# Shared two-column variance and reciprocal-root chain for both layer norms, output stage one step earlier, first-tile query bias taken from the cut rows, and adjusted Pool/Vector work splits

A Trainium2 kernel in raw Bass, reviewed for correctness before it was run.

## The reference

~~~python
import numpy as np
import jax
import jax.numpy as jnp
def _softmax(x, axis=-1):
    return jax.nn.softmax(x, axis=axis)
def _gelu(x):
    return jax.nn.gelu(x, approximate=True)
def _silu(x):
    return jax.nn.silu(x)
def _sigmoid(x):
    return jax.nn.sigmoid(x)
def _layernorm(x, axis=-1, eps=1e-05):
    m = jnp.mean(x, axis=axis, keepdims=True)
    v = jnp.var(x, axis=axis, keepdims=True)
    return (x - m) / jnp.sqrt(v + eps)
def _scatter_add(tgt, idx, src, axis=0):
    return tgt.at[idx].add(src)
def _segment_sum(src, seg, n):
    return jax.ops.segment_sum(src, seg, n)
kernel_name = 'mk_seq_postln_d1_jaxref_r4_fa5f1f'
def setup_inputs(seed: int=0):
    np.random.seed(seed)
    _w = jnp.asarray
    def _L0_attn_setup():
        import jax, jax.numpy as jnp
        import numpy as np
        D_MODEL = 256
        N_HEADS = 16
        D_LATENT = 64
        HEAD_DIM = D_MODEL // N_HEADS
        def apply_rope(x):
            B, T, H, D = x.shape
            inv_freq = 1.0 / 10000.0 ** (jnp.arange(0, D, 2, dtype=jnp.float32) / D)
            t = jnp.arange(T, dtype=jnp.float32)
            freqs = t[:, None] * inv_freq[None, :]
            sin_f = jnp.sin(freqs)[None, :, None, :]
            cos_f = jnp.cos(freqs)[None, :, None, :]
            x1, x2 = jnp.split(x, 2, axis=-1)
            return jnp.concatenate([x1 * cos_f - x2 * sin_f, x1 * sin_f + x2 * cos_f], axis=-1)
        key = jax.random.key(seed)
        ks = jax.random.split(key, 10)
        B, T = (4, 1024)
        s = lambda fan_in: 1.0 / np.sqrt(fan_in)
        return {'x': jax.random.normal(ks[0], (B, T, D_MODEL), dtype=jnp.float32), 'Wq': jax.random.normal(ks[1], (D_MODEL, D_MODEL), dtype=jnp.float32) * s(D_MODEL), 'bq': jnp.zeros((D_MODEL,), jnp.float32), 'Wdown': jax.random.normal(ks[2], (D_MODEL, D_LATENT), dtype=jnp.float32) * s(D_MODEL), 'bdown': jnp.zeros((D_LATENT,), jnp.float32), 'Wup': jax.random.normal(ks[3], (D_LATENT, 2 * D_MODEL), dtype=jnp.float32) * s(D_LATENT), 'bup': jnp.zeros((2 * D_MODEL,), jnp.float32), 'Wout': jax.random.normal(ks[4], (D_MODEL, D_MODEL), dtype=jnp.float32) * s(D_MODEL), 'bout': jnp.zeros((D_MODEL,), jnp.float32)}
    _L0_attn_in = _L0_attn_setup()
    def _L0_ffn_setup():
        import jax, jax.numpy as jnp
        import numpy as np
        CAPACITY_FACTOR = 0.5
        key = jax.random.key(seed)
        ks = jax.random.split(key, 5)
        B, S, D, F = (4, 1024, 256, 1024)
        scale_in = 1.0 / np.sqrt(D)
        scale_ff = 1.0 / np.sqrt(F)
        return {'hidden_states': jax.random.normal(ks[0], (B, S, D), dtype=jnp.float32), 'w_router': jax.random.normal(ks[1], (D,), dtype=jnp.float32) * scale_in, 'W1': jax.random.normal(ks[2], (D, F), dtype=jnp.float32) * scale_in, 'b1': jnp.zeros((F,), dtype=jnp.float32), 'W2': jax.random.normal(ks[3], (F, D), dtype=jnp.float32) * scale_ff, 'b2': jnp.zeros((D,), dtype=jnp.float32)}
    _L0_ffn_in = _L0_ffn_setup()
    _d = {'L0_attn_x': _L0_attn_in['x'], 'L0_attn_Wq': _L0_attn_in['Wq'], 'L0_attn_bq': _L0_attn_in['bq'], 'L0_attn_Wdown': _L0_attn_in['Wdown'], 'L0_attn_bdown': _L0_attn_in['bdown'], 'L0_attn_Wup': _L0_attn_in['Wup'], 'L0_attn_bup': _L0_attn_in['bup'], 'L0_attn_Wout': _L0_attn_in['Wout'], 'L0_attn_bout': _L0_attn_in['bout'], 'L0_ffn_w_router': _L0_ffn_in['w_router'], 'L0_ffn_W1': _L0_ffn_in['W1'], 'L0_ffn_b1': _L0_ffn_in['b1'], 'L0_ffn_W2': _L0_ffn_in['W2'], 'L0_ffn_b2': _L0_ffn_in['b2']}
    _x0 = _d['L0_attn_x']
    _d['L0_attn_x'] = jax.random.normal(jax.random.fold_in(jax.random.key(seed), 1), (8, 1024, 256), dtype=_x0.dtype)
    del _x0
    return _d
def reference(L0_attn_x, L0_attn_Wq, L0_attn_bq, L0_attn_Wdown, L0_attn_bdown, L0_attn_Wup, L0_attn_bup, L0_attn_Wout, L0_attn_bout, L0_ffn_w_router, L0_ffn_W1, L0_ffn_b1, L0_ffn_W2, L0_ffn_b2):
    def _L0_attn_ref(x, Wq, bq, Wdown, bdown, Wup, bup, Wout, bout):
        import jax, jax.numpy as jnp
        import numpy as np
        D_MODEL = 256
        N_HEADS = 16
        D_LATENT = 64
        HEAD_DIM = D_MODEL // N_HEADS
        def apply_rope(x):
            B, T, H, D = x.shape
            inv_freq = 1.0 / 10000.0 ** (jnp.arange(0, D, 2, dtype=jnp.float32) / D)
            t = jnp.arange(T, dtype=jnp.float32)
            freqs = t[:, None] * inv_freq[None, :]
            sin_f = jnp.sin(freqs)[None, :, None, :]
            cos_f = jnp.cos(freqs)[None, :, None, :]
            x1, x2 = jnp.split(x, 2, axis=-1)
            return jnp.concatenate([x1 * cos_f - x2 * sin_f, x1 * sin_f + x2 * cos_f], axis=-1)
        B, T, D = x.shape
        H, Dh = (N_HEADS, HEAD_DIM)
        q = x @ Wq + bq
        kv_latent = x @ Wdown + bdown
        kv = kv_latent @ Wup + bup
        q = q.reshape(B, T, H, Dh)
        kv = kv.reshape(B, T, H, 2 * Dh)
        k, v = jnp.split(kv, 2, axis=-1)
        q = apply_rope(q)
        k = apply_rope(k)
        att = jnp.einsum('bthd,btgd->bthg', q, k) / jnp.sqrt(jnp.float32(Dh))
        att = jax.nn.softmax(att, axis=-1)
        out = jnp.einsum('bthg,btgd->bthd', att, v)
        out = out.reshape(B, T, D)
        return out @ Wout + bout
    def _L0_ffn_ref(hidden_states, w_router, W1, b1, W2, b2):
        import jax, jax.numpy as jnp
        import numpy as np
        CAPACITY_FACTOR = 0.5
        B, S, D = hidden_states.shape
        k = int(S * CAPACITY_FACTOR)
        scores = jnp.einsum('bsd,d->bs', hidden_states, w_router)
        top_scores, top_idx = jax.lax.top_k(scores, k)
        weights = jax.nn.sigmoid(top_scores)
        selected = jnp.take_along_axis(hidden_states, top_idx[:, :, None], axis=1)
        h = jax.nn.gelu(jnp.einsum('bkd,df->bkf', selected, W1) + b1)
        processed = jnp.einsum('bkf,fd->bkd', h, W2) + b2
        update = weights[:, :, None] * processed
        def scatter_one(xb, ib, ub):
            return xb.at[ib].add(ub)
        output = jax.vmap(scatter_one)(hidden_states, top_idx, update)
        return output
    x = L0_attn_x
    x = _layernorm(x + _L0_attn_ref(x, L0_attn_Wq, L0_attn_bq, L0_attn_Wdown, L0_attn_bdown, L0_attn_Wup, L0_attn_bup, L0_attn_Wout, L0_attn_bout), axis=-1)
    x = _layernorm(x + _L0_ffn_ref(x, L0_ffn_w_router, L0_ffn_W1, L0_ffn_b1, L0_ffn_W2, L0_ffn_b2), axis=-1)
    return x
_drawn_inputs = setup_inputs
def setup_inputs(seed=0):
    import zlib
    import numpy as np
    out = dict(_drawn_inputs(seed))
    spreads = {'L0_attn_bq': (0.0, 0.1),
     'L0_attn_bdown': (0.0, 0.1),
     'L0_attn_bup': (0.0, 0.1),
     'L0_attn_bout': (0.0, 0.1),
     'L0_ffn_b1': (0.0, 0.517),
     'L0_ffn_b2': (0.0, 0.354)}
    factors = {}
    for name, (base, spread) in spreads.items():
        noise = np.random.default_rng([zlib.crc32(name.encode()), seed]).standard_normal(out[name].shape)
        drawn = base * np.exp(spread * noise) if base else spread * noise
        out[name] = jnp.asarray(drawn.astype(out[name].dtype))
    for name, factor in factors.items():
        out[name] = (out[name] * factor).astype(out[name].dtype)
    return out
~~~

## The kernel before

This version passed the check below.

Parts that the change does not touch are left out, as marked.

~~~python
from contextlib import ExitStack
import concourse.bass as bass
from concourse import mybir
F32 = mybir.dt.float32
BF16 = mybir.dt.bfloat16
U32 = mybir.dt.uint32
ALU = mybir.AluOpType
ACT = mybir.ActivationFunctionType
AX = mybir.AxisListType
P = 128
EPS = 1e-5
def build_layer(nc, xT, x, Wq, Wdown, bdown, Wup, Wout, biases, w_router, W1, b1, W2, out,
                x1_dram, score_dram, chosen_dram, proc_dram):
    N, D = out.shape
    H, DH = 16, D // 16
    L = Wdown.shape[1]
    F = W1.shape[1]
    S = 1024
    B = N // S
    TB = S // P
    K = S // 2
    SB_ = K // P
    KD = D // P
    FT = F // P
    PAIRS = H * H * DH
    ZROW = B * K
    TILES = B * TB
    QH_POOL = (11, 10, 6, 6, 9, 9, 11, 12)
    PG_POOL = (11, 10, 7, 7, 10, 9, 12, 11)
    SCALE = float(DH) ** -0.5
    with ExitStack() as ctx:
        def sb(name, shape, dt=F32):
            return ctx.enter_context(nc.sbuf_tensor(name, shape, dt))
        def ps(name):
            return ctx.enter_context(nc.psum_tensor(name, [P, 512], F32))
        def sem(name):
            return ctx.enter_context(nc.semaphore(name))
        wq_sb = sb("wq_sb", [P, KD, D])
# ... lines 39 to 45 left out
        router_sb = sb("router_sb", [P, D])
        bias_sb = sb("bias_sb", [1, 3 * D])
        bias_rest = sb("bias_rest", [1, 3 * D])
        bias_cut = sb("bias_cut", [1, 3, 3 * D], BF16)
        bias_parts = sb("bias_parts", [3, 3 * D], BF16)
        ones_parts = sb("ones_parts", [3, P], BF16)
        ones_col = sb("ones_col", [P, 1], BF16)
        ident = sb("ident", [P, P])
        after = sb("after", [P, P])
        minus_half = sb("minus_half", [P, 1])
        zero_rows = sb("zero_rows", [P, 4 * D])
        xT_sb = sb("xT_sb", [P, 4, KD, P])
        x_sb = sb("x_sb", [P, 4, D])
        latT_sb = sb("latT_sb", [L + 1, P])
        q_sb = sb("q_sb", [P, 2, D])
        kv_sb = sb("kv_sb", [P, 4, 2 * D])
        qk_prod = sb("qk_prod", [P, 2, PAIRS])
        logits = sb("logits", [P, 2, H * H])
        neg_max = sb("neg_max", [P, 2, H])
        expo = sb("expo", [P, H * H])
        row_sum = sb("row_sum", [P, H])
        row_inv = sb("row_inv", [P, H])
        probs = sb("probs", [P, 2, H * H])
        pv_prod = sb("pv_prod", [P, 2, PAIRS])
        oT_sb = sb("oT_sb", [P, KD, P])
        resid = sb("resid", [P, D])
        total = sb("total", [P, 1])
        neg_mean = sb("neg_mean", [P, 1])
        square_junk = sb("square_junk", [P, D])
        square_sum = sb("square_sum", [P, 1])
        var_eps = sb("var_eps", [P, 1])
        rstd = sb("rstd", [P, 1])
        x1_sb = sb("x1_sb", [P, 4, D])
        score_junk = sb("score_junk", [P, D])
        score_new = sb("score_new", [P, TB])
        score_old = sb("score_old", [P, TB])
        score_row = sb("score_row", [P, S])
        beats = sb("beats", [P, TB, S], BF16)
        ties = sb("ties", [P, TB, P], BF16)
        rank_f = sb("rank_f", [P, TB])
        rank_u = sb("rank_u", [P, TB], U32)
# ... lines 87 to 96 left out
        hidT = sb("hidT", [P, FT, K])
        proc_sb = sb("proc_sb", [P, 2, D])
        x1_back = sb("x1_back", [P, 2, D])
        upd = sb("upd", [P, 2, D])
        upd_gated = sb("upd_gated", [P, D])
        z_sb = sb("z_sb", [P, 4, D])
        z_total = sb("z_total", [P, 1])
        z_neg_mean = sb("z_neg_mean", [P, 4])
        z_square_junk = sb("z_square_junk", [P, D])
        z_square_sum = sb("z_square_sum", [P, 1])
        z_var_eps = sb("z_var_eps", [P, 4])
        z_rstd = sb("z_rstd", [P, 4])
        out_sb = sb("out_sb", [P, 2, D])
        psQ, psKV, psO0, psO1, psW, psF0, psF1, psR = [ps(n) for n in
            ("psQ", "psKV", "psO0", "psO1", "psW", "psF0", "psF1", "psR")]
        psO = [psO0, psO1]
        psF = [psF0, psF1]
        proj_loaded, rest_loaded, parts_loaded = sem("proj_loaded"), sem("rest_loaded"), sem("parts_loaded")
        xT_loaded = [sem(f"xT_loaded{i}") for i in range(4)]
        x_loaded = [sem(f"x_loaded{i}") for i in range(4)]
        x1_stored = [sem(f"x1_stored{i}") for i in range(4)]
# ... lines 118 to 121 left out
        x1_back_loaded = [sem(f"x1_back_loaded{i}") for i in range(2)]
        out_stored = [sem(f"out_stored{i}") for i in range(2)]
        upd_gathered = [sem(f"upd_gathered{i}") for i in range(2)]
        passed = {"DVE": sem("dve_passed"), "Pool": sem("pool_passed"), "SP": sem("sp_passed")}
        pool_cleared, consts_ready, dve_consts = sem("pool_cleared"), sem("consts_ready"), sem("dve_consts")
        bias_step = sem("bias_step")
        lat_made, lat_copied = sem("lat_made"), sem("lat_copied")
        q_made, q_copied, kv_made, kv_copied = sem("q_made"), sem("q_copied"), sem("kv_made"), sem("kv_copied")
        qk_pool, qk_dve, logits_ready = sem("qk_pool"), sem("qk_dve"), sem("logits_ready")
        max_ready, exp_ready = sem("max_ready"), sem("exp_ready")
        inv_ready, probs_ready = sem("inv_ready"), sem("probs_ready")
        pv_pool, pv_dve, oT_made, oT_copied = sem("pv_pool"), sem("pv_dve"), sem("oT_made"), sem("oT_copied")
        attn_made, resid_ready, mean_ready = sem("attn_made"), sem("resid_ready"), sem("mean_ready")
        square_ready, var_ready, rstd_ready = sem("square_ready"), sem("var_ready"), sem("rstd_ready")
        x1_ready, score_ready = sem("x1_ready"), sem("score_ready")
        gated_ready, z_ready, zmean_ready = sem("gated_ready"), sem("z_ready"), sem("zmean_ready")
        zsquare_ready, zvar_ready, zrstd_ready = sem("zsquare_ready"), sem("zvar_ready"), sem("zrstd_ready")
        out_ready = sem("out_ready")
        score_kept, compared, ranked = sem("score_kept"), sem("compared"), sem("ranked")
        rank_added = sem("rank_added")
        rank_step, routed, gate_exped = sem("rank_step"), sem("routed"), sem("gate_exped")
        kept_route, last_route, last_gate, gate_summed = (sem("kept_route"), sem("last_route"), sem("last_gate"),
                                                          sem("gate_summed"))
        chosenT_made, chosenT_copied = sem("chosenT_made"), sem("chosenT_copied")
        hid_made, hid_ready, proc_made, proc_ready = sem("hid_made"), sem("hid_ready"), sem("proc_made"), sem("proc_ready")
        def wait(eng, s, value):
            if not (isinstance(value, int) and value <= 0):
                eng.wait_ge(s, value)
        def wait_alone(eng, s, value):
            wait(eng, s, value)
            if not isinstance(value, int):
                eng.sem_inc(passed[eng.engine.name], 1)
        N_PROJ, N_REST = 5, 6
        N_ZERO = 1 + 2 * B * K // S
        QK, SM, PV, SUM, OUT, NORM = 1, 2, 3, 4, 5, 6
        LAST = 3 * TB + 4
        FIRST = 5
        def late(t, lag):
            return (t - LAST - lag) % TB
        def late_uses(b, t, lag):
            return (b - 3) * (TB // 2) + (t - LAST % TB - lag) // 2 + 1
        def has(T, lag):
            return not isinstance(T, int) or 0 <= T - lag < TILES
        def batch(b, lag):
            return not isinstance(b, int) or 0 <= b - lag < B
        def program(eng, step):
            for b in range(FIRST):
# ... lines 169 to 186 left out
        def _(sp):
# ... lines 188 to 198 left out
            load_xT(1, 1)
            sp.wait_ge(bias_step, 5)
            for c in range(3):
                sp.dma_start(bias_parts[c:c + 1, :], bias_cut[:, c, :]).then_inc(parts_loaded, 16)
            sp.dma_start(wout_sb[:], Wout.rearrange("(a k) n -> k a n", a=KD)).then_inc(rest_loaded, 16)
            sp.dma_start(router_sb[:], w_router.broadcast_to([P, D])).then_inc(rest_loaded, 16)
# ... lines 205 to 211 left out
            def step(b, t):
                T = b * TB + t
                if has(T, 0):
                    load_xT(T + 2, t + 2)
                if has(T, OUT - 1):
                    i = T - OUT + 1
                    c = (t - OUT + 1) % 4
                    wait_alone(sp, resid_ready, i - 3)
                    sp.dma_start(x_sb[:, c, :], x[bass.ds(i * P, P), :]).then_inc(x_loaded[c], 16)
                if has(T, LAST):
                    f = T - LAST
                    wait_alone(sp, z_ready, f - 1)
                    sp.dma_start(x1_back[:, t % 2, :], x1_dram[bass.ds(f * P, P), :]
                                 ).then_inc(x1_back_loaded[t % 2], 16)
                if has(T, LAST + 4):
                    f = T - LAST - 4
                    u = late(t, 4) % 2
                    wait_alone(sp, out_ready, f + 1)
                    sp.dma_start(out[bass.ds(f * P, P), :], out_sb[:, u, :]).then_inc(out_stored[u], 16)
                if has(T, NORM):
                    i = T - NORM
                    c = (t - NORM) % 4
                    wait_alone(sp, x1_ready, i + 1)
                    sp.dma_start(x1_dram[bass.ds(i * P, P), :], x1_sb[:, c, :]).then_inc(x1_stored[c], 16)
                if batch(b, 1) and t == 5:
                    wait_alone(sp, score_kept, b)
                    sp.dma_start(score_dram.rearrange("a (t p) -> (a p) t", p=P), score_old[:],
# ... lines 239 to 241 left out
                    sp.dma_start(score_row[:], score_dram.broadcast_to([P, S])).then_inc(row_loaded, 16)
                if batch(b, 2) and t == 4:
                    wait_alone(sp, chosen_scattered, 16 * TB * (b - 1))
                    wait_alone(sp, chosenT_made, KD * (b - 2))
                    sp.dma_start(chosen_x[:], chosen_dram.rearrange("(s p) d -> p s d", p=P)
                                 ).then_inc(chosen_loaded, 16)
                if batch(b, 1) and t == 6:
                    for c in range(4):
                        wait_alone(sp, x1_stored[c], 16 * TB // 4 * b)
# ... lines 251 to 253 left out
                if batch(b, 3):
                    if t == 1 and isinstance(b, int) and b == 3:
                        sp.wait_ge(zero_stored, 16 * N_ZERO)
                    for s in slot_tiles(t):
                        n = (b - 3) * SB_ + s
                        wait_alone(sp, proc_ready, n + 1)
                        sp.dma_start(proc_dram[bass.ds(n * P, P), :], proc_sb[:, s % 2, :]
                                     ).then_inc(proc_stored[s % 2], 16)
                if isinstance(b, int) and b == 0 and t == 0:
                    sp.wait_ge(dve_consts, 1)
                    sp.dma_start(proc_dram[ZROW:ZROW + 1, :], zero_rows[0:1, 0:D]).then_inc(zero_stored, 16)
                    rows = S // 2
# ... lines 266 to 269 left out
            for c in range(2):
                sp.wait_ge(out_stored[c], 16 * TILES // 2)
                sp.wait_ge(proc_stored[c], 16 * B * SB_ // 2)
                sp.wait_ge(xT_loaded[c], 16 * (TILES // 4 + 1))
# ... lines 274 to 276 left out
        def _(pe):
            def bias_rows(acc, n):
                pe.matmul(acc[:, 0:D], ones_parts[:], bias_parts[:, n * D:(n + 1) * D], start=True, stop=False)
            def step(b, t):
                T = b * TB + t
                if has(T, 0):
                    c = t % 4
                    wait(pe, xT_loaded[c], 16 * (2 * b + t // 4 + 1))
                    wait(pe, kv_copied, T)
                    for a in range(KD):
                        mm = pe.matmul(psKV[0:L, 0:P], wdown_sb[:, a, :], xT_sb[:, c, a, :],
                                       start=(a == 0), stop=(a == KD - 1))
                    mm.then_inc(lat_made, 1)
                    if isinstance(T, int) and T == 0:
                        pe.wait_ge(parts_loaded, 48)
                    wait(pe, q_copied, T)
                    bias_rows(psQ, 0)
                    for a in range(KD):
                        mm = pe.matmul(psQ[:, 0:D], xT_sb[:, c, a, :], wq_sb[:, a, :],
                                       start=False, stop=(a == KD - 1))
                    mm.then_inc(q_made, 1)
                if has(T, 0):
                    wait(pe, lat_copied, T + 1)
                    pe.matmul(psKV[:], latT_sb[:], wup_sb[:], start=True, stop=True).then_inc(kv_made, 1)
                if has(T, SUM):
                    i = T - SUM
                    u = (t - SUM) % 2
                    wait(pe, oT_copied, i)
                    for g in range(H):
                        if g == 0:
                            wait(pe, pv_pool, i + 1)
                        if g == PG_POOL[t - 1]:
                            wait(pe, pv_dve, i + 1)
                        for a in range(KD):
                            mm = pe.matmul(psO[a][:, 0:P], pv_prod[:, u, g * D + a * P:g * D + (a + 1) * P], ident[:],
                                           start=(g == 0), stop=(g == H - 1), is_transpose=True)
                    mm.then_inc(oT_made, 1)
                if batch(b, 2) and t == 4:
                    wait(pe, chosen_loaded, 16 * (b - 1))
                    wait(pe, proc_ready, (b - 2) * SB_)
# ... lines 317 to 353 left out
                if batch(b, lag):
                    for j in tiles:
# ... lines 356 to 358 left out
                        for n in range(TB):
                            mm = pe.matmul(psR[:, n:n + 1], beats[:, j, n * P:(n + 1) * P], ones_col[:],
                                           start=(j == 0 and n == 0), stop=False, skip_group_check=True)
                        mm = pe.matmul(psR[:, j:j + 1], ties[:, j, :], ones_col[:],
                                       start=False, stop=(j == TB - 1), skip_group_check=True)
                        mm.then_inc(rank_added, 1)
            pe.wait_ge(proj_loaded, 16 * N_PROJ)
            pe.wait_ge(consts_ready, 1)
            pe.wait_ge(dve_consts, 1)
            program(pe, step)
        @block.scalar
        def _(act):
            def step(b, t):
                T = b * TB + t
                if has(T, LAST + 1):
                    f = T - LAST - 1
                    n = late(t, 1)
                    u = n % 2
                    wait(act, upd_gathered[u], 16 * late_uses(b, t, 1))
                    if n == 0:
                        wait(act, last_gate, b - 2)
                    wait(act, z_ready, f)
                    nc.scalar.activation(upd_gated[:], upd[:, u, :], ACT.Copy, scale=gate[2][:, n:n + 1]
                                         ).then_inc(gated_ready, 1)
                if has(T, LAST + 2):
                    f = T - LAST - 2
                    wait(act, z_ready, f + 1)
                    z = late(t, 2) % 4
                    wait(act, out_ready, f - 3)
                    nc.scalar.activation(z_neg_mean[:, z:z + 1], z_total[:], ACT.Copy, scale=-1.0 / D
                                         ).then_inc(zmean_ready, 1)
                    wait(act, zmean_ready, f + 1)
                    wait(act, zvar_ready, f)
                    wait(act, zsquare_ready, f)
                    nc.scalar.activation(z_square_junk[:], z_sb[:, z, :], ACT.Square, bias=z_neg_mean[:, z:z + 1],
                                         accum_out=z_square_sum[:]).then_inc(zsquare_ready, 1)
                if has(T, 0):
                    wait(act, lat_made, T + 1)
                    wait(act, kv_made, T)
                    nc.scalar.activation(latT_sb[0:L, :], psKV[0:L, 0:P], ACT.Identity, bias=bdown_sb[:]
                                         ).then_inc(lat_copied, 1)
                    wait(act, q_made, T + 1)
                    wait(act, qk_dve, T - 1)
                    wait(act, qk_pool, T - 1)
                    nc.scalar.activation(q_sb[:, t % 2, :], psQ[:, 0:D], ACT.Copy, scale=SCALE).then_inc(q_copied, 1)
                    wait(act, kv_made, T + 1)
                    wait(act, pv_dve, T - 3)
                    wait(act, pv_pool, T - 3)
                    nc.scalar.activation(kv_sb[:, t % 4, :], psKV[:], ACT.Copy).then_inc(kv_copied, 1)
                if has(T, OUT):
                    i = T - OUT
                    wait(act, resid_ready, i + 1)
                    wait(act, x1_ready, i)
                    nc.scalar.activation(neg_mean[:], total[:], ACT.Copy, scale=-1.0 / D).then_inc(mean_ready, 1)
                    wait(act, mean_ready, i + 1)
                    wait(act, var_ready, i)
                    wait(act, square_ready, i)
                    nc.scalar.activation(square_junk[:], resid[:], ACT.Square, bias=neg_mean[:],
                                         accum_out=square_sum[:]).then_inc(square_ready, 1)
                if batch(b, 1) and t == 6:
                    wait(act, score_kept, b)
                    wait(act, gate_summed, b - 1)
                    nc.scalar.activation(gate_exp[:], score_old[:], ACT.Exp, scale=-1.0).then_inc(gate_exped, 1)
                if has(T, SM):
                    i = T - SM
                    u = (t - SM) % 2
                    wait(act, max_ready, i + 1)
                    wait(act, probs_ready, i)
                    for h in range(H):
                        e = nc.scalar.activation(expo[:, h * H:(h + 1) * H], logits[:, u, h * H:(h + 1) * H], ACT.Exp,
                                                 bias=neg_max[:, u, h:h + 1], accum_out=row_sum[:, h:h + 1])
                    e.then_inc(exp_ready, 1)
                if has(T, SUM):
# ... lines 432 to 447 left out
                        wait(act, proc_made, (b - lag) * SB_)
                        nc.scalar.activation(hidT[:, f, :], psF[f % 2][:], ACT.Gelu_apprx_tanh,
                                             bias=b1_sb[:, f:f + 1]).then_inc(hid_ready, 1)
                if batch(b, 3):
                    for s in slot_tiles(t):
                        wait(act, proc_made, (b - 3) * SB_ + s + 1)
                        wait(act, proc_stored[s % 2], 16 * ((b - 3) * (SB_ // 2) + s // 2))
                        nc.scalar.activation(proc_sb[:, s % 2, :], psF[s % 2][:, 0:D], ACT.Copy).then_inc(proc_ready, 1)
            act.wait_ge(proj_loaded, 16 * N_PROJ)
            program(act, step)
        def heads(ap, h0, h1):
            return ap.rearrange("p (h d) -> p h d", h=H)[:, h0:h1, :].unsqueeze(2).broadcast_to([P, h1 - h0, H, DH])
        def qk_products(eng, t, h0, h1):
            u = t % 2
            keys = kv_sb[:, t % 4, :].rearrange("p (g e) -> p g e", g=H)[:, :, 0:DH]
            return eng.tensor_tensor(
                qk_prod[:, u, h0 * H * DH:h1 * H * DH].rearrange("p (h g d) -> p h g d", h=h1 - h0, g=H),
                heads(q_sb[:, u, :], h0, h1), keys.unsqueeze(1).broadcast_to([P, h1 - h0, H, DH]), ALU.mult)
        def pv_products(eng, t, g0, g1):
            u = t % 2
            weight = probs[:, u, :].rearrange("p (h g) -> p g h", h=H)[:, g0:g1, :]
            values = kv_sb[:, t % 4, :].rearrange("p (g e) -> p g e", g=H)[:, g0:g1, DH:2 * DH]
            return eng.tensor_tensor(
                pv_prod[:, u, g0 * H * DH:g1 * H * DH].rearrange("p (g h d) -> p g h d", g=g1 - g0, h=H),
                weight.unsqueeze(3).broadcast_to([P, g1 - g0, H, DH]),
                values.unsqueeze(2).broadcast_to([P, g1 - g0, H, DH]), ALU.mult)
        @block.gpsimd
        def _(pool):
# ... lines 476 to 479 left out
                               pattern=[[-1, P]], channel_multiplier=1).then_inc(pool_cleared, 1)
            pool.affine_select(out=after[:], in_=after[:], compare_op=ALU.is_gt, fill=0.0, base=0,
                               pattern=[[1, P]], channel_multiplier=-1).then_inc(pool_cleared, 1)
            pool.wait_ge(pool_cleared, 4)
            pool.memset(minus_half[:], -0.5).then_inc(consts_ready, 1)
            pool.wait_ge(dve_consts, 1)
            pool.wait_ge(consts_ready, 1)
            def step(b, t):
                T = b * TB + t
                if has(T, NORM):
                    i = T - NORM
                    wait(pool, var_ready, i + 1)
                    wait(pool, x1_ready, i)
                    pool.tensor_tensor(rstd[:], var_eps[:], minus_half[:], ALU.pow).then_inc(rstd_ready, 1)
                if has(T, LAST + 3):
                    f = T - LAST - 3
                    c = late(t, 3) % 4
                    wait(pool, zvar_ready, f + 1)
                    wait(pool, out_ready, f - 3)
                    pool.tensor_tensor(z_rstd[:, c:c + 1], z_var_eps[:, c:c + 1], minus_half[:], ALU.pow
                                       ).then_inc(zrstd_ready, 1)
                if has(T, QK):
                    i = T - QK
                    wait(pool, q_copied, i + 1)
                    wait(pool, kv_copied, i + 1)
                    wait(pool, logits_ready, 2 * (i - 1))
                    qk_products(pool, t - QK, 0, QH_POOL[t]).then_inc(qk_pool, 1)
                if has(T, LAST):
                    f = T - LAST
                    n = late(t, 0)
                    if n == 0:
                        for c in range(2):
# ... lines 512 to 518 left out
                if has(T, PV):
                    i = T - PV
                    wait(pool, probs_ready, i + 1)
                    wait(pool, oT_made, i - 1)
                    pv_products(pool, t - PV, 0, PG_POOL[t]).then_inc(pv_pool, 1)
                if batch(b, 2) and scattered_tiles(t):
                    if t == 2:
                        wait(pool, routed, b - 1)
                        wait(pool, batch_loaded, 16 * (b - 1))
                        wait_alone(pool, chosen_loaded, 16 * (b - 2))
                    for n in scattered_tiles(t):
                        pool.indirect_dma_start(chosen_dram, bass.IndirectOffsetOnAxis(rank_u[:, n:n + 1], 0),
                                                x1_batch[:, n, :], None, bounds_check=K - 1, oob_is_err=False
                                                ).then_inc(chosen_scattered, 16)
            program(pool, step)
        @block.vector
        def _(dve):
            dve.memset(latT_sb[L:L + 1, :], 1.0)
            dve.memset(ones_parts[:], 1.0)
            dve.memset(ones_col[:], 1.0)
            dve.memset(slot_base[:], float(-ZROW))
            dve.memset(zero_rows[:], 0.0).then_inc(dve_consts, 1)
            dve.wait_ge(proj_loaded, 16 * N_PROJ)
            dve.tensor_copy(bias_cut[:, 0, :], bias_sb[:]).then_inc(bias_step, 1)
            dve.wait_ge(bias_step, 1)
            dve.tensor_tensor(bias_rest[:], bias_sb[:], bias_cut[:, 0, :], ALU.subtract).then_inc(bias_step, 1)
            dve.wait_ge(bias_step, 2)
            dve.tensor_copy(bias_cut[:, 1, :], bias_rest[:]).then_inc(bias_step, 1)
            dve.wait_ge(bias_step, 3)
            dve.tensor_tensor(bias_rest[:], bias_rest[:], bias_cut[:, 1, :], ALU.subtract).then_inc(bias_step, 1)
            dve.wait_ge(bias_step, 4)
            dve.tensor_copy(bias_cut[:, 2, :], bias_rest[:]).then_inc(bias_step, 1)
            dve.wait_ge(consts_ready, 1)
            def reduce_logits(u, h0, h1):
                return dve.tensor_reduce(
                    logits[:, u, h0 * H:h1 * H],
                    qk_prod[:, u, h0 * H * DH:h1 * H * DH].rearrange("p (n d) -> p n d", d=DH), AX.X, ALU.add)
            def step(b, t):
                T = b * TB + t
                if batch(b, 3) and t == 4:
                    for c in range(2):
                        wait(dve, upd_gathered[c], (b - 3) * (16 * TB // 2))
                    wait(dve, kept_route, b - 2)
                    dve.tensor_copy(route[2][:], route[1][:]).then_inc(last_route, 1)
                if has(T, SM):
                    i = T - SM
                    wait(dve, exp_ready, i - 1)
                    wait(dve, qk_dve, i + 1)
                    reduce_logits((t - SM) % 2, QH_POOL[t - 1], H).then_inc(logits_ready, 1)
                    wait(dve, qk_pool, i + 1)
                    reduce_logits((t - SM) % 2, 0, QH_POOL[t - 1]).then_inc(logits_ready, 1)
                if has(T, NORM):
                    i = T - NORM
                    c = (t - NORM) % 4
                    if isinstance(T, int) and T == NORM:
                        dve.wait_ge(rest_loaded, 16 * N_REST)
                    wait(dve, rstd_ready, i + 1)
                    wait(dve, x1_stored[c], 16 * (2 * b + (t - NORM) // 4))
                    dve.tensor_scalar(x1_sb[:, c, :], resid[:], neg_mean[:], rstd[:],
                                      ALU.add, ALU.mult).then_inc(x1_ready, 1)
                if has(T, LAST + 4):
                    f = T - LAST - 4
                    u = late(t, 4) % 2
                    z = late(t, 4) % 4
                    wait(dve, zrstd_ready, f + 1)
                    wait(dve, out_stored[u], 16 * (late_uses(b, t, 4) - 1))
                    dve.tensor_scalar(out_sb[:, u, :], z_sb[:, z, :], z_neg_mean[:, z:z + 1],
                                      z_rstd[:, z:z + 1], ALU.add, ALU.mult).then_inc(out_ready, 1)
                if has(T, OUT):
                    i = T - OUT
                    c = (t - OUT) % 4
                    wait(dve, attn_made, i + 1)
                    wait(dve, x_loaded[c], 16 * (2 * b + (t - OUT) // 4 + 1))
                    wait(dve, x1_ready, i)
                    wait(dve, mean_ready, i)
                    dve.scalar_tensor_tensor(out=resid[:], in0=psW[:, 0:D], scalar=1.0, in1=x_sb[:, c, :],
                                             op0=ALU.mult, op1=ALU.add, accum_out=total[:]).then_inc(resid_ready, 1)
                if has(T, SM):
                    wait(dve, logits_ready, 2 * (T - SM + 1))
                    dve.tensor_reduce(neg_max[:, (t - SM) % 2, :], logits[:, (t - SM) % 2, :].rearrange("p (h g) -> p h g", h=H), AX.X, ALU.max,
                                      negate=True).then_inc(max_ready, 1)
                if has(T, NORM):
                    i = T - NORM
                    c = (t - NORM) % 4
                    wait(dve, x1_ready, i + 1)
                    wait(dve, score_ready, i)
                    if t == NORM:
                        wait(dve, score_kept, b)
                    n = (t - NORM) % TB
                    dve.tensor_tensor_reduce(out=score_junk[:], in0=x1_sb[:, c, :], in1=router_sb[:], scale=1.0,
                                             scalar=0.0, op0=ALU.mult, op1=ALU.add,
                                             accum_out=score_new[:, n:n + 1]).then_inc(score_ready, 1)
                if batch(b, 1) and t == 5:
                    wait(dve, score_ready, TB * b)
                    wait(dve, score_stored, 16 * (b - 1))
# ... lines 614 to 620 left out
                if has(T, LAST + 1):
# ... lines 622 to 624 left out
                    wait(dve, gated_ready, f + 1)
                    wait(dve, x1_back_loaded[u], 16 * late_uses(b, t, 1))
                    wait(dve, out_ready, f - 3)
                    wait(dve, zmean_ready, f)
                    dve.scalar_tensor_tensor(out=z_sb[:, z, :], in0=x1_back[:, u, :], scalar=2.0, in1=upd_gated[:],
                                             op0=ALU.mult, op1=ALU.add, accum_out=z_total[:]).then_inc(z_ready, 1)
                if has(T, PV):
                    wait(dve, inv_ready, i + 1)
# ... lines 633 to 638 left out
                if has(T, QK):
                    i = T - QK
                    wait(dve, q_copied, i + 1)
                    wait(dve, kv_copied, i + 1)
                    wait(dve, logits_ready, 2 * (i - 1))
                    qk_products(dve, t - QK, QH_POOL[t], H).then_inc(qk_dve, 1)
                if has(T, PV):
                    i = T - PV
                    wait(dve, probs_ready, i + 1)
                    wait(dve, oT_made, i - 1)
                    pv_products(dve, t - PV, PG_POOL[t], H).then_inc(pv_dve, 1)
                lag, tiles = compared_tiles(t)
                if batch(b, lag):
                    if t == 6:
                        wait(dve, row_loaded, 16 * b)
                    for j in tiles:
# ... lines 655 to 661 left out
                        dve.scalar_tensor_tensor(out=ties[:, j, :], in0=score_row[:, j * P:(j + 1) * P], scalar=own,
                                                 in1=after[:], op0=ALU.is_equal, op1=ALU.mult).then_inc(compared, 1)
                if batch(b, 3) and t == 1:
                    wait(dve, last_route, b - 3)
                    wait(dve, last_gate, b - 3)
                    dve.tensor_copy(gate[1][:], gate[0][:])
                    dve.tensor_copy(route[1][:], route[0][:]).then_inc(kept_route, 1)
                if batch(b, 2) and t == 1:
                    r = 3 * (b - 2)
                    wait(dve, rank_added, TB * (b - 1))
                    wait(dve, chosen_scattered, 16 * TB * (b - 2))
                    dve.tensor_copy(rank_f[:], psR[:, 0:TB]).then_inc(ranked, 1)
                    wait(dve, gate_exped, b - 1)
                    dve.tensor_scalar(gate_sum[:], gate_exp[:], 1.0, None, ALU.add).then_inc(gate_summed, 1)
                    wait(dve, ranked, b - 1)
                    dve.tensor_scalar(chosen[:], rank_f[:], float(K), None, ALU.is_lt)
                    dve.tensor_scalar(route_f[:], rank_f[:], slot_base[:], None, ALU.add).then_inc(rank_step, 1)
                    dve.tensor_copy(rank_u[:], rank_f[:])
                    dve.tensor_scalar(slot_base[:], slot_base[:], float(K), None, ALU.add)
                    wait(dve, rank_step, r + 1)
                    dve.tensor_tensor(route_f[:], route_f[:], chosen[:], ALU.mult).then_inc(rank_step, 1)
                    wait(dve, gate_summed, b - 1)
                    wait(dve, kept_route, b - 2)
                    dve.reciprocal(gate[0][:], gate_sum[:])
                    wait(dve, rank_step, r + 2)
                    dve.tensor_scalar(route[0][:], route_f[:], float(ZROW), None, ALU.add).then_inc(rank_step, 1)
                    wait(dve, rank_step, r + 3)
                    dve.tensor_copy(rank_f[:], route_f[:]).then_inc(routed, 1)
                if has(T, OUT):
                    wait(dve, square_ready, T - OUT + 1)
                    dve.tensor_scalar(var_eps[:], square_sum[:], 1.0 / D, EPS, ALU.mult, ALU.add).then_inc(var_ready, 1)
                if has(T, LAST + 2):
                    f = T - LAST - 2
                    z = late(t, 2) % 4
                    wait(dve, zsquare_ready, f + 1)
                    wait(dve, zrstd_ready, f - 3)
                    dve.tensor_scalar(z_var_eps[:, z:z + 1], z_square_sum[:], 1.0 / D, EPS, ALU.mult, ALU.add
                                      ).then_inc(zvar_ready, 1)
                if batch(b, 3) and t == 4:
                    wait(dve, gated_ready, (b - 3) * TB)
                    dve.tensor_copy(gate[2][:], gate[1][:]).then_inc(last_gate, 1)
            program(dve, step)
_WEIGHTS = ["Wq", "Wdown", "bdown", "Wup", "Wout", "biases", "w_router", "W1", "b1", "W2"]
def kernel(L0_attn_x, L0_attn_Wq, L0_attn_bq, L0_attn_Wdown, L0_attn_bdown, L0_attn_Wup, L0_attn_bup, L0_attn_Wout,
           L0_attn_bout, L0_ffn_w_router, L0_ffn_W1, L0_ffn_b1, L0_ffn_W2, L0_ffn_b2):
    import numpy as np
    import concourse.bacc as bacc
# ... lines 709 to 722 left out
    arrays = {k: np.ascontiguousarray(v) for k, v in arrays.items()}
    nc = bacc.Bacc("TRN2", target_bir_lowering=False, num_devices=1)
    ap = {k: nc.dram_tensor(k, v.shape, mybir.dt.from_np(v.dtype), kind="ExternalInput").ap()
          for k, v in arrays.items()}
    out = nc.dram_tensor("out", (Bn * Sn, Dn), F32, kind="ExternalOutput").ap()
    x1_dram = nc.dram_tensor("x1_dram", (Bn * Sn, Dn), F32, kind="Internal").ap()
    score_dram = nc.dram_tensor("score_dram", (1, Sn), F32, kind="Internal").ap()
    chosen_dram = nc.dram_tensor("chosen_dram", (Sn // 2, Dn), F32, kind="Internal").ap()
    proc_dram = nc.dram_tensor("proc_dram", (Bn * Sn // 2 + 1, Dn), F32, kind="Internal").ap()
# ... lines 732 to 735 left out
~~~

## The change

The two layer norms each ran a small variance op on the Vector engine and a small power op on Pool in every step. This version puts both sums of squares in one `[P, 2]` tile, so one `tensor_scalar` and one `pow` per step serve both norms, and the final output moves from lag `LAST + 4` to `LAST + 3`. The first tile's query bias is added by three one-row matmuls straight from `bias_cut`, so the Tensor engine need not wait for the `bias_parts` DMAs before its first projection. Two entries of the Pool/Vector split tables are also rebalanced.

~~~diff
--- before.py
+++ after.py
@@ -24,10 +24,10 @@
     FT = F // P
     PAIRS = H * H * DH
     ZROW = B * K
     TILES = B * TB
-    QH_POOL = (11, 10, 6, 6, 9, 9, 11, 12)
-    PG_POOL = (11, 10, 7, 7, 10, 9, 12, 11)
+    QH_POOL = (11, 9, 6, 6, 9, 9, 11, 12)
+    PG_POOL = (11, 10, 7, 7, 10, 9, 11, 11)
     SCALE = float(DH) ** -0.5
     with ExitStack() as ctx:
         def sb(name, shape, dt=F32):
             return ctx.enter_context(nc.sbuf_tensor(name, shape, dt))
@@ -51,9 +51,9 @@
         ones_parts = sb("ones_parts", [3, P], BF16)
         ones_col = sb("ones_col", [P, 1], BF16)
         ident = sb("ident", [P, P])
         after = sb("after", [P, P])
-        minus_half = sb("minus_half", [P, 1])
+        minus_half = sb("minus_half", [P, 2])
         zero_rows = sb("zero_rows", [P, 4 * D])
         xT_sb = sb("xT_sb", [P, 4, KD, P])
         x_sb = sb("x_sb", [P, 4, D])
         latT_sb = sb("latT_sb", [L + 1, P])
@@ -71,11 +71,11 @@
         resid = sb("resid", [P, D])
         total = sb("total", [P, 1])
         neg_mean = sb("neg_mean", [P, 1])
         square_junk = sb("square_junk", [P, D])
-        square_sum = sb("square_sum", [P, 1])
-        var_eps = sb("var_eps", [P, 1])
-        rstd = sb("rstd", [P, 1])
+        square_sums = sb("square_sums", [P, 2])
+        vars_eps = sb("vars_eps", [P, 2])
+        rstds = sb("rstds", [P, 2])
         x1_sb = sb("x1_sb", [P, 4, D])
         score_junk = sb("score_junk", [P, D])
         score_new = sb("score_new", [P, TB])
         score_old = sb("score_old", [P, TB])
@@ -102,11 +102,8 @@
         z_sb = sb("z_sb", [P, 4, D])
         z_total = sb("z_total", [P, 1])
         z_neg_mean = sb("z_neg_mean", [P, 4])
         z_square_junk = sb("z_square_junk", [P, D])
-        z_square_sum = sb("z_square_sum", [P, 1])
-        z_var_eps = sb("z_var_eps", [P, 4])
-        z_rstd = sb("z_rstd", [P, 4])
         out_sb = sb("out_sb", [P, 2, D])
         psQ, psKV, psO0, psO1, psW, psF0, psF1, psR = [ps(n) for n in
             ("psQ", "psKV", "psO0", "psO1", "psW", "psF0", "psF1", "psR")]
         psO = [psO0, psO1]
@@ -131,12 +128,12 @@
         max_ready, exp_ready = sem("max_ready"), sem("exp_ready")
         inv_ready, probs_ready = sem("inv_ready"), sem("probs_ready")
         pv_pool, pv_dve, oT_made, oT_copied = sem("pv_pool"), sem("pv_dve"), sem("oT_made"), sem("oT_copied")
         attn_made, resid_ready, mean_ready = sem("attn_made"), sem("resid_ready"), sem("mean_ready")
-        square_ready, var_ready, rstd_ready = sem("square_ready"), sem("var_ready"), sem("rstd_ready")
+        square_ready, vars_ready, rstds_ready = sem("square_ready"), sem("vars_ready"), sem("rstds_ready")
         x1_ready, score_ready = sem("x1_ready"), sem("score_ready")
         gated_ready, z_ready, zmean_ready = sem("gated_ready"), sem("z_ready"), sem("zmean_ready")
-        zsquare_ready, zvar_ready, zrstd_ready = sem("zsquare_ready"), sem("zvar_ready"), sem("zrstd_ready")
+        zsquare_ready = sem("zsquare_ready")
         out_ready = sem("out_ready")
         score_kept, compared, ranked = sem("score_kept"), sem("compared"), sem("ranked")
         rank_added = sem("rank_added")
         rank_step, routed, gate_exped = sem("rank_step"), sem("routed"), sem("gate_exped")
@@ -222,11 +219,11 @@
                     f = T - LAST
                     wait_alone(sp, z_ready, f - 1)
                     sp.dma_start(x1_back[:, t % 2, :], x1_dram[bass.ds(f * P, P), :]
                                  ).then_inc(x1_back_loaded[t % 2], 16)
-                if has(T, LAST + 4):
-                    f = T - LAST - 4
-                    u = late(t, 4) % 2
+                if has(T, LAST + 3):
+                    f = T - LAST - 3
+                    u = late(t, 3) % 2
                     wait_alone(sp, out_ready, f + 1)
                     sp.dma_start(out[bass.ds(f * P, P), :], out_sb[:, u, :]).then_inc(out_stored[u], 16)
                 if has(T, NORM):
                     i = T - NORM
@@ -286,12 +283,17 @@
                     for a in range(KD):
                         mm = pe.matmul(psKV[0:L, 0:P], wdown_sb[:, a, :], xT_sb[:, c, a, :],
                                        start=(a == 0), stop=(a == KD - 1))
                     mm.then_inc(lat_made, 1)
+                    wait(pe, q_copied, T)
                     if isinstance(T, int) and T == 0:
-                        pe.wait_ge(parts_loaded, 48)
-                    wait(pe, q_copied, T)
-                    bias_rows(psQ, 0)
+                        pe.wait_ge(bias_step, 5)
+                        for n in range(3):
+                            pe.matmul(psQ[:, 0:D], ones_parts[0:1, :], bias_cut[:, n, 0:D], start=(n == 0), stop=False)
+                    else:
+                        if isinstance(T, int) and T == 1:
+                            pe.wait_ge(parts_loaded, 48)
+                        bias_rows(psQ, 0)
                     for a in range(KD):
                         mm = pe.matmul(psQ[:, 0:D], xT_sb[:, c, a, :], wq_sb[:, a, :],
                                        start=False, stop=(a == KD - 1))
                     mm.then_inc(q_made, 1)
@@ -387,12 +389,12 @@
                     wait(act, out_ready, f - 3)
                     nc.scalar.activation(z_neg_mean[:, z:z + 1], z_total[:], ACT.Copy, scale=-1.0 / D
                                          ).then_inc(zmean_ready, 1)
                     wait(act, zmean_ready, f + 1)
-                    wait(act, zvar_ready, f)
+                    wait(act, vars_ready, T - OUT)
                     wait(act, zsquare_ready, f)
                     nc.scalar.activation(z_square_junk[:], z_sb[:, z, :], ACT.Square, bias=z_neg_mean[:, z:z + 1],
-                                         accum_out=z_square_sum[:]).then_inc(zsquare_ready, 1)
+                                         accum_out=square_sums[:, 1:2]).then_inc(zsquare_ready, 1)
                 if has(T, 0):
                     wait(act, lat_made, T + 1)
                     wait(act, kv_made, T)
                     nc.scalar.activation(latT_sb[0:L, :], psKV[0:L, 0:P], ACT.Identity, bias=bdown_sb[:]
@@ -410,12 +412,12 @@
                     wait(act, resid_ready, i + 1)
                     wait(act, x1_ready, i)
                     nc.scalar.activation(neg_mean[:], total[:], ACT.Copy, scale=-1.0 / D).then_inc(mean_ready, 1)
                     wait(act, mean_ready, i + 1)
-                    wait(act, var_ready, i)
+                    wait(act, vars_ready, T - OUT)
                     wait(act, square_ready, i)
                     nc.scalar.activation(square_junk[:], resid[:], ACT.Square, bias=neg_mean[:],
-                                         accum_out=square_sum[:]).then_inc(square_ready, 1)
+                                         accum_out=square_sums[:, 0:1]).then_inc(square_ready, 1)
                 if batch(b, 1) and t == 6:
                     wait(act, score_kept, b)
                     wait(act, gate_summed, b - 1)
                     nc.scalar.activation(gate_exp[:], score_old[:], ACT.Exp, scale=-1.0).then_inc(gate_exped, 1)
@@ -453,8 +455,9 @@
                         wait(act, proc_made, (b - 3) * SB_ + s + 1)
                         wait(act, proc_stored[s % 2], 16 * ((b - 3) * (SB_ // 2) + s // 2))
                         nc.scalar.activation(proc_sb[:, s % 2, :], psF[s % 2][:, 0:D], ACT.Copy).then_inc(proc_ready, 1)
             act.wait_ge(proj_loaded, 16 * N_PROJ)
+            act.wait_ge(dve_consts, 1)
             program(act, step)
         def heads(ap, h0, h1):
             return ap.rearrange("p (h d) -> p h d", h=H)[:, h0:h1, :].unsqueeze(2).broadcast_to([P, h1 - h0, H, DH])
         def qk_products(eng, t, h0, h1):
@@ -485,20 +488,15 @@
             pool.wait_ge(dve_consts, 1)
             pool.wait_ge(consts_ready, 1)
             def step(b, t):
                 T = b * TB + t
-                if has(T, NORM):
-                    i = T - NORM
-                    wait(pool, var_ready, i + 1)
-                    wait(pool, x1_ready, i)
-                    pool.tensor_tensor(rstd[:], var_eps[:], minus_half[:], ALU.pow).then_inc(rstd_ready, 1)
-                if has(T, LAST + 3):
-                    f = T - LAST - 3
-                    c = late(t, 3) % 4
-                    wait(pool, zvar_ready, f + 1)
-                    wait(pool, out_ready, f - 3)
-                    pool.tensor_tensor(z_rstd[:, c:c + 1], z_var_eps[:, c:c + 1], minus_half[:], ALU.pow
-                                       ).then_inc(zrstd_ready, 1)
+                if has(T, NORM) or has(T, LAST + 3):
+                    wait(pool, vars_ready, T - NORM + 1)
+                    if has(T - 1, NORM):
+                        wait(pool, x1_ready, T - NORM)
+                    if has(T - 1, LAST + 3):
+                        wait(pool, out_ready, T - LAST - 3)
+                    pool.tensor_tensor(rstds[:], vars_eps[:], minus_half[:], ALU.pow).then_inc(rstds_ready, 1)
                 if has(T, QK):
                     i = T - QK
                     wait(pool, q_copied, i + 1)
                     wait(pool, kv_copied, i + 1)
@@ -536,8 +534,9 @@
             dve.memset(latT_sb[L:L + 1, :], 1.0)
             dve.memset(ones_parts[:], 1.0)
             dve.memset(ones_col[:], 1.0)
             dve.memset(slot_base[:], float(-ZROW))
+            dve.memset(square_sums[:], 0.0)
             dve.memset(zero_rows[:], 0.0).then_inc(dve_consts, 1)
             dve.wait_ge(proj_loaded, 16 * N_PROJ)
             dve.tensor_copy(bias_cut[:, 0, :], bias_sb[:]).then_inc(bias_step, 1)
             dve.wait_ge(bias_step, 1)
@@ -571,20 +570,20 @@
                     i = T - NORM
                     c = (t - NORM) % 4
                     if isinstance(T, int) and T == NORM:
                         dve.wait_ge(rest_loaded, 16 * N_REST)
-                    wait(dve, rstd_ready, i + 1)
+                    wait(dve, rstds_ready, i + 1)
                     wait(dve, x1_stored[c], 16 * (2 * b + (t - NORM) // 4))
-                    dve.tensor_scalar(x1_sb[:, c, :], resid[:], neg_mean[:], rstd[:],
+                    dve.tensor_scalar(x1_sb[:, c, :], resid[:], neg_mean[:], rstds[:, 0:1],
                                       ALU.add, ALU.mult).then_inc(x1_ready, 1)
-                if has(T, LAST + 4):
-                    f = T - LAST - 4
-                    u = late(t, 4) % 2
-                    z = late(t, 4) % 4
-                    wait(dve, zrstd_ready, f + 1)
-                    wait(dve, out_stored[u], 16 * (late_uses(b, t, 4) - 1))
+                if has(T, LAST + 3):
+                    f = T - LAST - 3
+                    u = late(t, 3) % 2
+                    z = late(t, 3) % 4
+                    wait(dve, rstds_ready, T - NORM + 1)
+                    wait(dve, out_stored[u], 16 * (late_uses(b, t, 3) - 1))
                     dve.tensor_scalar(out_sb[:, u, :], z_sb[:, z, :], z_neg_mean[:, z:z + 1],
-                                      z_rstd[:, z:z + 1], ALU.add, ALU.mult).then_inc(out_ready, 1)
+                                      rstds[:, 1:2], ALU.add, ALU.mult).then_inc(out_ready, 1)
                 if has(T, OUT):
                     i = T - OUT
                     c = (t - OUT) % 4
                     wait(dve, attn_made, i + 1)
@@ -686,18 +685,16 @@
                     wait(dve, rank_step, r + 2)
                     dve.tensor_scalar(route[0][:], route_f[:], float(ZROW), None, ALU.add).then_inc(rank_step, 1)
                     wait(dve, rank_step, r + 3)
                     dve.tensor_copy(rank_f[:], route_f[:]).then_inc(routed, 1)
-                if has(T, OUT):
-                    wait(dve, square_ready, T - OUT + 1)
-                    dve.tensor_scalar(var_eps[:], square_sum[:], 1.0 / D, EPS, ALU.mult, ALU.add).then_inc(var_ready, 1)
-                if has(T, LAST + 2):
-                    f = T - LAST - 2
-                    z = late(t, 2) % 4
-                    wait(dve, zsquare_ready, f + 1)
-                    wait(dve, zrstd_ready, f - 3)
-                    dve.tensor_scalar(z_var_eps[:, z:z + 1], z_square_sum[:], 1.0 / D, EPS, ALU.mult, ALU.add
-                                      ).then_inc(zvar_ready, 1)
+                if has(T, OUT) or has(T, LAST + 2):
+                    if has(T, OUT):
+                        wait(dve, square_ready, T - OUT + 1)
+                    if has(T, LAST + 2):
+                        wait(dve, zsquare_ready, T - LAST - 1)
+                    wait(dve, rstds_ready, T - OUT)
+                    dve.tensor_scalar(vars_eps[:], square_sums[:], 1.0 / D, EPS, ALU.mult, ALU.add
+                                      ).then_inc(vars_ready, 1)
                 if batch(b, 3) and t == 4:
                     wait(dve, gated_ready, (b - 3) * TB)
                     dve.tensor_copy(gate[2][:], gate[1][:]).then_inc(last_gate, 1)
             program(dve, step)
~~~

## The check

The check is the build for the chip, then a run in the instruction-level simulator with its race detector on. The run must end, and the outputs must be finite and agree with the reference within bounds. The ways it can end:

A. it passes
B. a data race: two accesses to the same memory (SBUF, PSUM or DRAM) that nothing orders, a PSUM bank conflict among them
C. a semaphore race: a wait that different increments can meet, or an increment or clear that is not ordered with a wait and can change what the wait sees
D. deadlock or hang: instructions wait on each other for ever, whether the build finds the cycle, the simulator stops, or the run times out
E. NaN or inf turns up in an output or on the way
F. wrong values: finite, but they differ from the reference by more than the check allows
G. a read of memory that was never written or still holds another tile's data, or an access out of bounds
H. the build refuses the kernel: no space, an operand or instruction that the hardware rules do not allow, or a check of the builder such as low-precision accumulation
I. the chip stops the program with an error

## The review, before the run

Constants: TB = 8, TILES = 64, OUT = 5, NORM = 6, LAST = 28.

**Shared counters (highest risk).** The Vector op runs when `has(T, OUT) or has(T, LAST + 2)`, that is T = 5..68 or 30..93. The union 5..93 has no hole, so `vars_ready` is T-4 after step T. Pool runs for 6..69 or 31..94, union 6..94, so `rstds_ready` is T-5 after step T.
- Pool waits `vars_ready, T - NORM + 1` = T-5, the Vector op of step T-1. At T = 94 it needs 89 and the total is 89.
- Vector overwrites `vars_eps` after `wait(dve, rstds_ready, T - OUT)` = T-5, so Pool's step T has read the old values.
- Pool overwrites `rstds` after `x1_ready >= T-6` and `out_ready >= T-31`, both counts as of the end of Vector step T-1. The `has(T - 1, ...)` guards begin at T = 7 and T = 32 and still cover T = 70, where 64 is asked and 64 exist.

**`square_sums`.** ACT writes column 1 at lag `LAST + 2` and column 0 at lag OUT. Both follow `wait(act, vars_ready, T - OUT)`, the read of step T-1. Vector reads both after `square_ready >= T-4` and `zsquare_ready >= T-29`, which match tiles T-5 and T-30. At T = 30 ACT waits for 25, so the last read of the unused column is ordered before its first write.

**Uninitialised column.** For T < 30 Vector reads column 1, which `dve.memset(square_sums[:], 0.0)` fills. That memset precedes the one that increments `dve_consts`. The new `act.wait_ge(dve_consts, 1)` orders it before ACT's writes, and `square_ready` carries that order back to Vector. The unused value becomes 1e-5 and its power about 316, which is finite. `minus_half` is two wide and fully set.

**Right tile.** Vector at T uses `rstds[:, 0:1]` for tile T-6 and `rstds[:, 1:2]` for tile T-31. Both come from `vars_eps` of step T-1, whose tiles are T-6 and T-31. In the drain, column 0 is only recomputed from stale finite data and not used.

**Output slots.** With lag 3, f = 8(b-3) + t-7, so `late(t, 3) % 2` is f % 2 and `late_uses(b, t, 3) - 1` is f // 2, the earlier stores of that slot. SP uses the same `u` and each slot still receives 32 stores. `z_sb` and `z_neg_mean` keep four slots and the `out_ready, f - 3` guard, which the earlier output only loosens.

**Deadlock.** Pool's power for step T needs only Vector step T-1 and stands at the front of Pool's step, before gathers and scatters. ACT's z branch already waited for Vector step T-1 through `zvar_ready`. The output's wait equals the one the x1 normalisation makes. No edge points to a later step.

**Query bias.** `pe.wait_ge(bias_step, 5)` follows all three cuts, and `ones_parts` is covered by `dve_consts`. Operands are `[1, P]` and `[1, D]` bf16 on partition 0. Columns 0:D are the query bias, as in `bias_rows(psQ, 0)`. `start` is set only for n = 0, so the group accumulates correctly under the Trainium skill's PSUM page rule on the first matmul's flag. At T = 1 PE waits for `parts_loaded` 48 before the first use of `bias_parts`; later users follow in PE order.

**Split tables.** `QH_POOL[t - 1]` and `PG_POOL[t - 1]` in the consumers index the producing step, and t = 0 wraps to entry 7. `logits_ready` counts both halves and `oT_made` the whole tile, so moving a boundary leaves no unguarded region.

**Numerics.** Norm arithmetic is unchanged; tile 0's bias sum can differ only by rounding.

Least trust: the merged `vars_ready`/`rstds_ready` chain at its edges, T = 30..32 and 68..70, which counts out. The remaining doubt is the elided code, which could still name a removed tile or semaphore.

Chances: A 91%, B 3%, C 1%, D 2%, E 0.5%, F 1%, G 0.5%, H 1%, I 0%.

Forecast: A

## The result

The version passed the check.

## Why

The printed result is one pass of the whole version. No run leaves out a single guard, so each slip below is reasoned from the code and is not run. TB is 8, TILES 64, OUT 5, NORM 6, LAST 28.

**One counter for two norms.** The Vector op runs under `if has(T, OUT) or has(T, LAST + 2):`. The ranges are T = 5..68 and 30..93, and their union 5..93 has no gap. So `vars_ready` reaches T-4 at the end of step T. Pool's `pow` covers 6..69 and 31..94, again without a gap, so `rstds_ready` reaches T-5.

This continuity is what lets `T - OUT` and `T - NORM + 1` serve as targets for both norms. At T = 94 Pool asks for 89, and 5..93 holds exactly 89 increments. With fewer tiles the ranges could separate, and a target counted from T would then exceed the increments made.

**The `square_sums` handshake.** ACT writes column 1 or column 0 in step T only after `wait(act, vars_ready, T - OUT)`, which is Vector's read in step T-1. Vector reads both columns after `square_ready` T-4 and `zsquare_ready` T-29. In steps 30..68 ACT raises `square_ready` after its column 1 write of the same step, so on the in-order ACT queue that wait covers the write too. In the drain, T = 69..93, dropping the `zsquare_ready` wait would leave ACT's write of column 1 unordered with that read.

**The two results.** Vector overwrites `vars_eps` after `wait(dve, rstds_ready, T - OUT)`, which is Pool's read in step T. Pool overwrites `rstds` after `x1_ready` T-6 and `out_ready` T-31, which are Vector's reads of both columns in step T-1. The `pow` also waits for `vars_ready` T-5, which Vector raises after both reads in step T-1, so on the in-order Vector queue that wait covers them too. The two guards name each reader; whether either could be dropped was not run.

The single-slot `rstds` replaces four z slots. The move to lag `LAST + 3` matches it: tile T-31 is consumed in the same step as the `pow` that made its value. At the old lag, in each step that also normalises an x1 tile, the `pow` that this normalisation waits for would already have replaced the value with the next tile's.

**The idle column.** Before T = 30, column 1 holds 0.0 from `dve.memset(square_sums[:], 0.0)`. The op gives EPS, and the power is about 316, finite and unused. Without the memset the op would read bytes never written. After T = 68, column 0 is old but finite.

**Output slots.** f = 8(b-3) + t-7, so `late(t, 3) % 2` is f's parity and `late_uses(b, t, 3) - 1` is f // 2. SP uses the same `u`, and each slot gets the 32 stores that the final wait expects. A lag changed in `f` but not in `u` on one engine would mismatch slot and data.

**First query bias.** `pe.wait_ge(bias_step, 5)` follows all three cuts. Only n = 0 sets `start`, so the three rows and the projections add up. `parts_loaded` is waited for at T = 1, before the first read of `bias_parts` in PE order.

**Splits.** Producers index by t and consumers by `t - 1`, and reuse waits for whole tiles through `logits_ready` and `oT_made`. A changed boundary therefore opens no gap.

**Not settled.** Whether the new `act.wait_ge(dve_consts, 1)` is needed is not shown: ACT's first writes also follow Vector increments such as `resid_ready`. The omitted lines cannot be judged, and no timing is shown.

## On a chip

The memset of `square_sums` carries no increment of its own; `dve_consts` is raised by the later `zero_rows` memset. The Trainium skill's page "VectorE: DVE Perf Modes" says the drain between Vector ops is not a data-visibility fence, so that a later op's increment vouches for the earlier memset rests on Vector's in-order execution, not on a chip run. Chip timing, and any gain from the merged ops and new splits, is shown by nothing here.

## The review in hindsight

The forecast was right. The deciding step was counting the union of the two active ranges: 5..93 for the Vector op and 6..94 for Pool, without a hole. That turned every T-based wait into an exact increment count, including 89 against 89 at T = 94.

The second useful step was checking each direction of the handshake separately. It matched `square_sums` against `vars_ready`, `vars_eps` against `rstds_ready`, and `rstds` against both `x1_ready` and `out_ready`. It also confirmed that the consumer at step T takes columns for tiles T-6 and T-31 from the same `pow`, which is why one slot suffices at the new lag.

One small weakness: it credits `act.wait_ge(dve_consts, 1)` with ordering the memset before ACT's writes, without noting that `resid_ready` already gives ACT a Vector increment from after it. This does not alter the outcome.

## What to carry to other kernels

When two pipelined stages are merged into one instruction with one counter, write out the trips on which each was active and check that the union has no gap; after a gap, a wait target of trip number minus a constant asks for increments that were never made. Guard the merged buffer against every reader of every column, and give the column that is idle during fill a defined, finite value. When a result loses slots, check that its consumer's lag still falls before the next overwrite.
